# A change to a kernel

A Trainium2 kernel in Tile. Each change is traced through the code before it is run; then its result is given, and at the end why.

## The inputs

From the reference program:

~~~python
kernel_name = 'mk_gnn_resnorm_d1_gnn_128_55a191'
def setup_inputs(seed: int = 0):
    np.random.seed(seed)
    _w = jnp.asarray
    def _rec_inputs():
        import jax
        import jax.numpy as jnp
        _gk = jax.random.key(seed)
        x = -1.785e-05 + 0.08841 * jax.random.normal(jax.random.fold_in(_gk, 1), (50000, 128), jnp.float32)
        _s = jax.random.randint(jax.random.fold_in(_gk, 2), (400000,), 0, 50000, jnp.int32)
        _d = jax.random.randint(jax.random.fold_in(_gk, 3), (400000,), 0, 50000, jnp.int32)
        _loop = jnp.arange(50000, dtype=jnp.int32)
        src = jnp.concatenate([_s, _d, _loop])
        dst = jnp.concatenate([_d, _s, _loop])
        _o = jnp.argsort(dst, stable=True)
        src = src[_o]
        dst = dst[_o]
        edge_type_16 = jax.random.randint(jax.random.fold_in(_gk, 12), (850000,), 0, 16, jnp.int32)
        return x, src, dst, edge_type_16
    x, src, dst, edge_type_16 = _rec_inputs()
    def _L0_gnn_setup():
        import jax, jax.numpy as jnp
        import numpy as np
        N_ENT = 50000
        N_REL = 16
        N_BASES = 8
        H_DIM = 128
        N_EDGES = 800000
        def _rgcn_layer(h, src, dst, rel, basis, w_comp, loop_w, bias):
            W = jnp.einsum('rb,bio->rio', w_comp, basis)
            seg = dst.astype(jnp.int32) * N_REL + rel.astype(jnp.int32)
            agg = jax.ops.segment_sum(h[src], seg, num_segments=N_ENT * N_REL)
            agg = agg.reshape(N_ENT, N_REL, -1)
            msg = jnp.einsum('nri,rio->no', agg, W)
            out = msg + h @ loop_w + bias
            return jax.nn.relu(out)
        key = jax.random.key(seed)
        ks = jax.random.split(key, 12)
        s = 1.0 / np.sqrt(H_DIM)
        inp = {'entity_emb': jax.random.normal(ks[0], (N_ENT, H_DIM), jnp.float32) * s, 'basis1': jax.random.normal(ks[1], (N_BASES, H_DIM, H_DIM), jnp.float32) * s, 'w_comp1': jax.random.normal(ks[2], (N_REL, N_BASES), jnp.float32) * (1.0 / np.sqrt(N_BASES)), 'loop_w1': jax.random.normal(ks[3], (H_DIM, H_DIM), jnp.float32) * s, 'bias1': jnp.zeros((H_DIM,), jnp.float32), 'basis2': jax.random.normal(ks[4], (N_BASES, H_DIM, H_DIM), jnp.float32) * s, 'w_comp2': jax.random.normal(ks[5], (N_REL, N_BASES), jnp.float32) * (1.0 / np.sqrt(N_BASES)), 'loop_w2': jax.random.normal(ks[6], (H_DIM, H_DIM), jnp.float32) * s, 'bias2': jnp.zeros((H_DIM,), jnp.float32), 'src': jax.random.randint(ks[7], (N_EDGES,), 0, N_ENT, jnp.int32), 'dst': jax.random.randint(ks[8], (N_EDGES,), 0, N_ENT, jnp.int32), 'rel_type': jax.random.randint(ks[9], (N_EDGES,), 0, N_REL, jnp.int32)}
        return inp
    _L0_gnn_all = _L0_gnn_setup()
    _L0_gnn_in = {k: v for k, v in _L0_gnn_all.items() if k in ('basis1', 'w_comp1', 'loop_w1', 'bias1', 'basis2', 'w_comp2', 'loop_w2', 'bias2', )}
    del _L0_gnn_all
    return {
        "x": x,
        "src": src,
        "dst": dst,
        "edge_type_16": edge_type_16,
        "L0_gnn_basis1": _L0_gnn_in["basis1"],
        "L0_gnn_w_comp1": _L0_gnn_in["w_comp1"],
        "L0_gnn_loop_w1": _L0_gnn_in["loop_w1"],
        "L0_gnn_bias1": _L0_gnn_in["bias1"],
        "L0_gnn_basis2": _L0_gnn_in["basis2"],
        "L0_gnn_w_comp2": _L0_gnn_in["w_comp2"],
        "L0_gnn_loop_w2": _L0_gnn_in["loop_w2"],
        "L0_gnn_bias2": _L0_gnn_in["bias2"],
    }
~~~

## The kernel

This version passes the check below. Parts that the changes do not touch are left out, as marked.

~~~python
from contextlib import ExitStack
import concourse.bass as bass
import concourse.tile as tile
from concourse import mybir
from concourse._compat import with_exitstack
from concourse.bass import ds
F32 = mybir.dt.float32
I32 = mybir.dt.int32
BF16 = mybir.dt.bfloat16
U8 = mybir.dt.uint8
U16 = mybir.dt.uint16
AF = mybir.ActivationFunctionType
OP = mybir.AluOpType
AX = mybir.AxisListType
PSUM = bass.MemoryType.PSUM
DRAM = bass.MemoryType.DRAM
P = 128
EPR = 850000
ROW = 10
WN = 12
K = P // WN
S = K * WN
RUN = 672
HALF = K // 2
LIVE = HALF * P
BITS = 6
# ... lines 27 to 32 stand in the diff
GATHERS = 6
EPS = 1e-5
BANK = 512
def divisor(n, most):
    return max(d for d in range(1, most + 1) if n % d == 0)
@with_exitstack
def tile_rgcn_resnorm(
    ctx: ExitStack,
    tc: tile.TileContext,
    x: bass.AP,
    edges: bass.AP,
    row_last: bass.AP,
    basis1: bass.AP,
    w_comp1: bass.AP,
    loop_w1: bass.AP,
    bias1: bass.AP,
    basis2: bass.AP,
    w_comp2: bass.AP,
    loop_w2: bass.AP,
    bias2: bass.AP,
    out: bass.AP,
):
    nc = tc.nc
# ... lines 56 to 71 stand in the diff
    consts = ctx.enter_context(tc.tile_pool(name="consts", bufs=1))
    ps_c = ctx.enter_context(tc.tile_pool(name="ps_c", bufs=1, space=PSUM))
    col = consts.tile([P, P], F32, name="col")
    nc.gpsimd.iota(col, pattern=[[1, P]], base=0, channel_multiplier=0, allow_small_or_imprecise_dtypes=True)
    part = consts.tile([P, 1], F32, name="part")
    nc.gpsimd.iota(part, pattern=[[0, 1]], base=0, channel_multiplier=1, allow_small_or_imprecise_dtypes=True)
    ident = consts.tile([P, P], F32, name="ident")
    nc.vector.tensor_scalar(ident, col, part, None, op0=OP.is_equal)
    fixed = ps_c.tile([P, BANK // P, P], F32, name="fixed")
    grid, apart = fixed[:, 0, :], fixed[:, 1, :]
    nc.vector.tensor_copy(grid, col)
    nc.vector.tensor_scalar(apart, col, -1.0, part, op0=OP.mult, op1=OP.add)
    eps = consts.tile([P, 1], F32, name="eps")
    nc.vector.memset(eps, EPS)
    COMP, BASIS, LOOP, BIAS, EACH = [], [], [], [], []
    its_rel = consts.tile([P, 1], F32, name="its_rel")
    its_rel1 = consts.tile([P, 1], F32, name="its_rel1")
    def weighed():
        steps = consts.tile([P, AT - 1], F32, name="steps")
        nc.gpsimd.iota(
            steps, pattern=[[NR, AT - 1]], base=NR, channel_multiplier=0, allow_small_or_imprecise_dtypes=True
        )
        passed = consts.tile([P, AT - 1], F32, name="passed")
        nc.vector.tensor_scalar(passed, steps, part, None, op0=OP.is_le)
        its_tile = consts.tile([P, 1], F32, name="its_tile")
        nc.vector.tensor_reduce(its_tile, passed, AX.X, OP.add)
        nc.vector.scalar_tensor_tensor(its_rel, its_tile, float(-NR), part, op0=OP.mult, op1=OP.add)
        nc.vector.tensor_scalar(its_rel1, its_rel, 1.0, None, op0=OP.add)
# ... lines 100 to 103 left out
        ):
# ... lines 105 to 119 left out
            nc.scalar.dma_start(
                ec, bass.AP(tensor=w_comp.tensor, offset=w_comp.offset, ap=[[0, AT], [NB, NR], [1, NB]])
            )
            each = consts.tile([P, AT, NB], F32, name=f"each{n}")
            nc.vector.tensor_tensor(
                each,
                ec[:, None, :].to_broadcast([P, AT, NB]),
                one_tile[:, :, None].to_broadcast([P, AT, NB]),
                op=OP.mult,
            )
            EACH.append(each)
    ps_a = ctx.enter_context(tc.tile_pool(name="ps_a", bufs=2, space=PSUM))
    ps_o = ctx.enter_context(tc.tile_pool(name="ps_o", bufs=1, space=PSUM))
    ps_n = ctx.enter_context(tc.tile_pool(name="ps_n", bufs=1, space=PSUM))
    ps_m = ctx.enter_context(tc.tile_pool(name="ps_m", bufs=1, space=PSUM))
    ps_h = ctx.enter_context(tc.tile_pool(name="ps_h", bufs=1, space=PSUM))
    def gather(to, of, idx):
        nc.gpsimd.indirect_dma_start(
            out=to, out_offset=None, in_=of, in_offset=bass.IndirectOffsetOnAxis(ap=idx, axis=0)
        )
    def turned(h, m, sb):
        tp = ps_o.tile([P, D], F32, name="po")
        nc.tensor.transpose(tp[:, :m], h, ident[:m, :m])
        hT = sb.tile([P, P], F32, name="hT")
        nc.scalar.copy(hT[:, :m], tp[:, :m])
        return hT[:, :m]
# ... lines 146 to 160 stand in the diff
    bit = fixed[:, 2:, :].rearrange("p a b -> p (a b)").bitcast(I32)
    spread = [consts.tile([HALF, S], F32, name=f"spread{h}") for h in range(2)]
    within = consts.tile([P, 1], F32, name="within")
    odd_i = consts.tile([P, 1], I32, name="odd_i")
# ... lines 165 to 170 stand in the diff
    nc.vector.memset(squares, 0.0)
    nc.vector.memset(picked, 0.0)
    def set_up(pool):
        for h in range(2):
            nc.gpsimd.iota(
                spread[h],
                pattern=[[1, S]],
                base=-h * HALF * WN,
                channel_multiplier=-WN,
                allow_small_or_imprecise_dtypes=True,
            )
            ahead = pool.tile([HALF, S], F32, name="ahead")
            nc.vector.tensor_scalar(ahead, spread[h], 0.0, None, op0=OP.is_ge)
            nc.vector.scalar_tensor_tensor(spread[h], spread[h], float(WN), ahead, op0=OP.is_lt, op1=OP.mult)
        later = pool.tile([HALF, 1], F32, name="later")
        nc.vector.tensor_scalar(later, part[:HALF], float(HALF), None, op0=OP.add)
        po = ps_o.tile([P, D], F32, name="po")
        nc.tensor.matmul(po[:S, :1], spread[0], part[:HALF], start=True, stop=False)
        nc.tensor.matmul(po[:S, :1], spread[1], later, start=False, stop=True)
        nc.vector.scalar_tensor_tensor(within[:S], po[:S, :1], float(-WN), part[:S], op0=OP.mult, op1=OP.add)
        yield
        none = pool.tile([P, NL // P], I32, name="none")
# ... lines 193 to 239 stand in the diff
        at = j * E + first
        if whole:
            nc.sync.dma_start(
                to[:whole], bass.AP(tensor=edges.tensor, offset=edges.offset + at, ap=[[step, whole], [1, length]])
            )
        for row in range(whole, P):
            left = min(E - first - row * step, length)
            if left > 0:
                nc.sync.dma_start(
                    to[row : row + 1, :left],
                    bass.AP(tensor=edges.tensor, offset=edges.offset + at + row * step, ap=[[left, 1], [1, left]]),
                )
    def closed_up(word, low, last, bits, wanted=None):
        for b in range(bits):
            step = 1 << b
            end = last - step
            if wanted is not None:
                end = min(end, wanted + (1 << bits) - (2 << b))
            for a in range(0, end, 2 * P):
                k = min(2 * P, end - a)
                nc.vector.tensor_scalar(
                    bit[:, :k], word[:, a + step : a + step + k], 1 << low + b, None, op0=OP.bitwise_and
                )
                moved = nc.vector.copy_predicated(word[:, a : a + k], bit[:, :k], word[:, a + step : a + step + k])
            yield moved
    def runs(g, pool, asked):
        r0 = g * P
        m = min(P, R - r0)
        word = pool.tile([P, RUN], I32, name="word")
        d_i = pool.tile([P, RUN + 1], I32, name="d_i")
# ... lines 270 to 278 left out
        s_i = pool.tile([P, RUN], I32, name="s_i")
        if ends:
            nc.vector.memset(s_i, 0)
        read(0, s_i, r0 * RUN, RUN, RUN)
        halves = word.bitcast(U16).rearrange("p (e h) -> p e h", h=2)
        quarters = word.bitcast(U8).rearrange("p (e q) -> p e q", q=4)
        first = pool.tile([P, 1], F32, name="run_first")
        nc.vector.tensor_copy(first, d_i[:, 0:1])
        k_f = pool.tile([P, RUN], F32, name="k_f")
        nc.vector.tensor_scalar(k_f, d_i[:, :RUN], first, None, op0=OP.subtract)
        filled = nc.scalar.copy(quarters[:, :, 3], r_i)
        loop = pool.tile([P, RUN], F32, name="loop_f")
        nc.vector.tensor_tensor(loop, d_i[:, 1:], d_i[:, :RUN], op=OP.subtract)
        nc.vector.scalar_tensor_tensor(quarters[:, :, 2], loop, 0.0, k_f, op0=OP.is_equal, op1=OP.mult)
        loops = pool.tile([P, 1], F32, name="loops")
        nc.vector.tensor_tensor(loops, d_i[:, RUN:], d_i[:, 0:1], op=OP.subtract)
        taken = pool.tile([P, 1], F32, name="taken")
        if ends:
            nc.vector.tensor_scalar(taken, part, float(m - 1), float(RUN), op0=OP.is_lt, op1=OP.mult)
            some = pool.tile([P, 1], F32, name="some")
            nc.vector.tensor_scalar(
                some, part, float(m - 1), float(min(RUN, E - (r0 + m - 1) * RUN)), op0=OP.is_equal, op1=OP.mult
            )
            nc.vector.tensor_add(taken, taken, some)
# ... lines 303 to 370 stand in the diff
        nc.vector.scalar_tensor_tensor(
            k_f, loop, 1.0, loop, op0=OP.mult, op1=OP.mult, accum_out=squares[:, g : g + 1]
        )
        yield
        itself = s_i.bitcast(F32)
        nc.vector.tensor_tensor(itself, s_i, d_i[:, :RUN], op=OP.is_equal)
        yield
        nc.vector.scalar_tensor_tensor(
# ... lines 379 to 395 stand in the diff
        word = pool.tile([P, RUN], I32, name="l_word")
        halves = word.bitcast(U16).rearrange("p (e h) -> p e h", h=2)
        nc.scalar.activation(halves[:, :, 0], r_i, AF.Identity, bias=1.0)
        nc.vector.tensor_tensor(k_f, place, k_f, op=OP.subtract)
        yield
        nc.vector.tensor_tensor(halves[:, :, 1], k_f, loop, op=OP.mult)
        yield
        yield from closed_up(word, 16, RUN, LBITS, LK)
        rel = pool.tile([P, LK], I32, name="l_rel")
        nc.vector.scalar_tensor_tensor(
            rel, col[:, :LK], loops, halves[:, :LK, 0], op0=OP.is_lt, op1=OP.mult
# ... lines 407 to 420 stand in the diff
            out_offset=bass.IndirectOffsetOnAxis(ap=to[:m], axis=0),
            in_=rel[:m],
# ... lines 423 to 429 stand in the diff
        total = ps_o.tile([P, D], F32, name="po")
        nc.tensor.matmul(total[:1, :2], ones[:, 0:1], pick, start=True, stop=True)
# ... lines 432 to 438 stand in the diff
        st = sb.tile([P, 6], F32, name="st")
        nc.vector.bn_stats(st[:m], t)
        mv = sb.tile([P, 2], F32, name="mv")
        nc.vector.bn_aggr(mv[:m], st[:m])
        sd = sb.tile([P, 1], F32, name="sd")
        nc.scalar.activation(sd[:m], mv[:m, 1:2], AF.Sqrt, bias=eps[:m])
        rs = sb.tile([P, 1], F32, name="rs")
        nc.vector.reciprocal(rs[:m], sd[:m])
        nm = sb.tile([P, 1], F32, name="nm")
        nc.vector.scalar_tensor_tensor(nm[:m], mv[:m, 0:1], -1.0, rs[:m], op0=OP.mult, op1=OP.mult)
        o = sb.tile([P, D], F32, name="o")
        nc.scalar.activation(o[:m], t, AF.Identity, bias=nm[:m], scale=rs[:m])
        return o
    def chunked():
        with (
            tc.tile_pool(name="pr", bufs=1) as pr,
            tc.tile_pool(name="hp", bufs=2) as hp,
            tc.tile_pool(name="sb", bufs=3) as sb,
        ):
            def at(c):
                return nc.values_load(
                    base_i[0:1, c : c + 1],
                    engines=[mybir.EngineType.SP],
                    min_val=0,
                    max_val=N - P,
                    skip_runtime_bounds_check_because="bases are clamped to N - P, and no node is below 0",
                )
            def weights(c, n):
                rel = hp.tile([P, LIVE], U8, name="rel")
                nc.sync.dma_start(
                    rel,
                    bass.AP(tensor=REL.tensor, offset=REL.offset + 2 * c * LIVE, ap=[[LIVE, AT], [0, NR], [1, LIVE]]),
                )
                is_rel = hp.tile([P, LIVE], F32, name="is_rel")
                nc.vector.tensor_scalar(is_rel, rel, its_rel, None, op0=OP.is_equal)
                yield
                pm = ps_m.tile([P, AT * PER * NB], F32, name="pm")
                of = pm.rearrange("e (t j) -> e t j", t=AT)
                for j in range(PER):
                    nc.tensor.matmul(
                        of[:, :, j * NB : (j + 1) * NB],
                        is_rel[:, j * P : (j + 1) * P],
                        EACH[n],
                        start=True,
                        stop=True,
                    )
                yield pm.rearrange("e (t b) -> e t b", b=NB)
            def loop_weights(i, n):
                m = min(AT, NT - i) * NR
                rel = hp.tile([P, 2, P], I32, name="lrel")
                for h in range(2):
                    nc.sync.dma_start(
                        rel[:m, h, :],
                        bass.AP(
                            tensor=LREL.tensor,
                            offset=LREL.offset + h * NL + i * P,
                            ap=[[P, m // NR], [0, NR], [1, P]],
                        ),
                    )
                is_rel = hp.tile([P, 2, P], F32, name="is_l")
                nc.vector.tensor_scalar(is_rel[:m], rel[:m], its_rel1[:m], None, op0=OP.is_equal)
                yield
                po = ps_o.tile([P, D], F32, name="po")
                for h in range(2):
                    nc.tensor.matmul(
                        po[:, : AT * NB], is_rel[:m, h, :], EACH[n][:m], start=h == 0, stop=h == 1
                    )
                lw = hp.tile([P, AT, NB], F32, name="lw")
                nc.scalar.copy(lw, po[:, : AT * NB].rearrange("e (t b) -> e t b", b=NB))
                yield lw
            def from_itself(i, of, n, lws):
# ... lines 510 to 535 left out
                po = ps_o.tile([P, D], F32, name="po")
# ... lines 537 to 551 left out
            def nodes_of(kept, c, k, st, n0, ls, xw, n):
# ... lines 553 to 557 left out
                nc.tensor.matmul(pn, own[: k * WN], st[: k * WN], start=True, stop=not c)
                if c:
                    shift = sb.tile([P, P], F32, name="shift")
                    nc.vector.tensor_scalar(shift, apart, dist[:, c - 1 : c], None, op0=OP.is_equal)
# ... lines 562 to 564 left out
                if c < C - 1:
                    kept = sb.tile([P, D], F32, name="kept")
                    nc.scalar.copy(kept, pn)
                if n == 0:
                    h = sb.tile([P, D], F32, name="h")
                    nc.scalar.activation(h, a, AF.Relu)
                    nc.sync.dma_start(H1[ds(n0, P), :], h)
                else:
                    t = sb.tile([P, D], F32, name="t")
                    nc.vector.scalar_tensor_tensor(t, a, 0.0, xw, op0=OP.max, op1=OP.add)
                    nc.sync.dma_start(out[ds(n0, P), :], normed(t, P, sb))
                return kept
            def done(steps):
                for _ in steps:
                    pass
            def asked(c):
# ... lines 581 to 605 stand in the diff
                def hot_of(c, pm):
                    own = hp.tile([P, K, WN], F32, name="own")
                    nc.vector.tensor_tensor(
                        own[:, : ks(c)],
                        grid[:, None, :WN].to_broadcast([P, ks(c), WN]),
                        key[:, c * K : c * K + ks(c), None].to_broadcast([P, ks(c), WN]),
                        op=OP.is_equal,
                    )
                    hot = hp.tile([P, K, NB, WN], F32, name="hot")
                    nc.vector.tensor_tensor(
                        hot[:, : ks(c)],
                        pm[:, c % Q * K : c % Q * K + ks(c), :, None].to_broadcast([P, ks(c), NB, WN]),
                        own[:, : ks(c), None, :].to_broadcast([P, ks(c), NB, WN]),
                        op=OP.mult,
                    )
                    return hot
                def loaded(n0):
                    ls = sb.tile([P, D], F32, name="ls_of")
                    nc.sync.dma_start(ls, L[n][ds(n0, P), :])
                    xw = None
                    if n:
                        xw = sb.tile([P, D], F32, name="xw")
                        nc.sync.dma_start(xw, x[ds(n0, P), :])
                    return ls, xw
# ... lines 630 to 648 stand in the diff
                        pm = next(weigh)
                        hot = hot_of(c, pm)
                    if c > 1:
                        kept = nodes_of(kept, c - 2, ks(c - 2), summed_up, base[2], *others, n)
                        others = loaded(base[1])
                    parts = own_parts[0] if own_parts else iter(())
                    next(parts, None)
                    aT = hp.tile([P, NB, S], F32, name="aT")
                    for k in range(0, ks(c), PER):
                        m = min(PER, ks(c) - k)
                        pa = ps_a.tile([P, BANK], F32, name="pa")
                        for i in range(m):
                            nc.tensor.matmul(
                                pa[:, i * NB * WN : (i + 1) * NB * WN],
# ... lines 663 to 667 left out
                        nc.scalar.copy(
                            aT[:, :, k * WN : (k + m) * WN].rearrange("d b (i w) -> d i b w", w=WN),
                            pa[:, : m * NB * WN].rearrange("d (i b w) -> d i b w", i=m, w=WN),
                        )
                        if k == 0:
                            next(parts, None)
                            if c:
                                summed_up = slots(c - 1, ks(c - 1), multiplied, n)
                            next(parts, None)
                    multiplied = aT
                    for parts in own_parts:
                        done(parts)
                    if c == 1:
                        others = loaded(base[1])
                    if c + 1 < C:
                        if (c + 1) % Q == 0:
                            pm = next(weigh)
                        hot = hot_of(c + 1, pm)
                        if c + 2 < C and (c + 2) % Q == 0:
                            weigh = weights(c + 2, n)
                            next(weigh)
                        own_parts = []
                        for i in own_nodes(c + 1):
                            own_parts.append(from_itself(i, of, n, lws))
                            if len(own_parts) == 1:
                                next(own_parts[0])
# ... lines 694 to 699 stand in the diff
                summed_up = slots(C - 1, ks(C - 1), multiplied, n)
                nodes_of(kept, C - 1, ks(C - 1), summed_up, base[0], *last, n)
            ordered.close()
    def summed():
        L1 = dram.tile([N, D], F32, name="L1")
        L2 = dram.tile([N, D], F32, name="L2")
        with tc.tile_pool(name="io", bufs=2) as io, tc.tile_pool(name="sbf", bufs=2) as sb:
            before = io.tile([P, P], F32, name="before", bufs=1)
            nc.vector.tensor_scalar(before, col, part, None, op0=OP.is_lt)
            def components(rl, p, n):
                hot = sb.tile([P, ROW, NR], F32, name="hot")
                nc.vector.tensor_tensor(
                    hot[:p],
                    col[:p, None, :NR].to_broadcast([p, ROW, NR]),
                    rl[:, :, None].to_broadcast([p, ROW, NR]),
                    op=OP.is_equal,
                )
                each = sb.tile([P, ROW, NB, NR], F32, name="each", bufs=1)
                nc.vector.tensor_tensor(
                    each[:p],
                    hot[:p, :, None, :].to_broadcast([p, ROW, NB, NR]),
                    COMP[n].rearrange("p r b -> p b r")[:p, None, :, :].to_broadcast([p, ROW, NB, NR]),
                    op=OP.mult,
# ... lines 723 to 755 left out
            def added(h, n, L):
                def block(r0, p):
# ... lines 758 to 765 left out
                    to = io.tile([P, ROW], I32, name="to_f")
# ... lines 767 to 770 left out
                    for e in range(ROW):
# ... lines 772 to 775 left out
                        for b in range(NB):
                            if b % (BANK // D) == 0:
                                mb = ps_a.tile([P, BANK], F32, name="pa")
# ... lines 779 to 785 left out
                            of = mb[:p, b % (BANK // D) * D : (b % (BANK // D) + 1) * D]
# ... lines 787 to 791 left out
                        at = tf[:p, e : e + 1]
                        tp = ps_o.tile([P, D], F32, name="po")
# ... lines 794 to 811 left out
                        nc.gpsimd.indirect_dma_start(
                            out=L,
                            out_offset=bass.IndirectOffsetOnAxis(ap=write[:p, 0:1], axis=0),
                            in_=new[:p],
                            in_offset=None,
# ... lines 817 to 837 left out
        nc.dram_tensor(name, a.shape, mybir.dt.from_np(a.dtype), kind="ExternalInput").ap()
# ... lines 839 to 844 left out
def laid_out(inputs):
    import numpy as np
    src, dst, rel = (np.asarray(inputs[k]).reshape(-1, EPR) for k in ("src", "dst", "edge_type_16"))
# ... lines 848 to 859 left out
~~~

## The check

Each version is built for the chip and then run in the instruction-level simulator with its race detector on. The run must end, and the outputs must be finite and agree with the reference within bounds. A version can fail by a data race, a semaphore race, a deadlock, NaN or inf, wrong values, a read of memory that it has not written, or a refusal by the build. The simulator fills memory that was never written with NaN and refuses most reads of bytes that still belong to an earlier tile. Tile gives a tile its slot at its first write; tiles of one tag take their slots in the order in which the code first writes them, while other ready work may be reordered; a deadlock over slots is found when the kernel is built.

## Change 1, to the kernel above

~~~diff
--- before.py
+++ after.py
@@ -27,6 +27,7 @@
 LK = 64
 LBITS = 10
 AHEAD = 4
+FETCH = 2
 AT = 8
 PER = 5
 Q = AT // 2
@@ -56,16 +57,22 @@
     N, D = x.shape
     NR, NB = w_comp1.shape
     E = edges.shape[1] // 3
-    R = -(-E // RUN)
-    C = -(-R // 2)
+    R, M = -(-E // RUN), E - N
+    C = -(-M // (K * P))
     NG, NT = -(-R // P), -(-N // P)
-    assert D == P and N >= P and edges.shape[0] == 1 and AT * NR == P and PER * NB * WN <= BANK and AT * PER * NB <= BANK and PER == HALF and S <= P and C >= 4 and N <= 1 << 16 and E % ROW == 0
+    ROWS = list(range(0, 2 * C, P)) if 2 * C <= P else [0, *range(P - 8, 2 * C, P)]
+    NP = NG * P * LIVE
+    def needed(j):
+        end = min(2 * C, ROWS[j + 1] if j + 1 < len(ROWS) else 2 * C) * LIVE
+        return min(NG - 1, -(-(end + LIVE) * E // (M * RUN * P)) - 1) if j else 0
+    assert D == P and N >= P and edges.shape[0] == 1 and AT * NR == P and PER * NB * WN <= BANK and AT * PER * NB <= BANK and PER == HALF and S <= P and C >= 4 and M > 0 and RUN - LK // 2 == LIVE and 2 * C <= NG * P and N <= 1 << 16 and E % ROW == 0
     full, rest = divmod(N, P)
     U = divisor(full, 15)
     assert E < 1 << 24 and 2 * N < 1 << 24
     dram = ctx.enter_context(tc.tile_pool(name="dram", bufs=1, space=DRAM))
     H1 = dram.tile([N, D], F32, name="H1")
-    REL = dram.tile([NG * P, LIVE], U8, name="REL")
+    FULL = dram.tile([2 * NP, 2], I32, name="FULL")
+    REL = dram.tile([2 * C + AT, LIVE], U8, name="REL")
     NL = -(-(N + LK) // P) * P
     LREL = dram.tile([2 * NL, 1], I32, name="LREL")
     L = [dram.tile([N, D], F32, name=f"L{n}") for n in range(2)]
@@ -146,15 +153,20 @@
     def column(j, first, ap):
         return bass.AP(tensor=edges.tensor, offset=edges.offset + j * E + first, ap=ap)
     rows = [consts.tile([P, K, D], F32, name=f"g{i}") for i in range(GATHERS)]
-    src = consts.tile([P, NG * P * HALF], I32, name="src")
-    key = consts.tile([P, NG * P * HALF], BF16, name="key")
+    src = consts.tile([P, 2 * C * HALF], I32, name="src")
+    key = consts.tile([P, 2 * C * HALF], BF16, name="key")
     base_i = consts.tile([1, C], I32, name="base_i")
     dist = consts.tile([P, C], F32, name="dist")
-    slot = consts.tile([P, NG * P // 2], F32, name="slot")
+    slot = consts.tile([P, C], F32, name="slot")
+    first_of = consts.tile([1, C], F32, name="first_of")
+    base1 = consts.tile([1, C], F32, name="base1")
+    minus = consts.tile([1, S], F32, name="minus")
+    nothing = consts.tile([P, LIVE, 2], I32, name="nothing")
+    apart_by = consts.tile([P, 1], F32, name="apart_by")
     bad = consts.tile([1, 1], I32, name="bad")
     squares = consts.tile([P, NG], F32, name="squares")
     odd = consts.tile([P, 1], F32, name="odd")
-    picked = consts.tile([P, 5 * NG + 3], F32, name="picked")
+    picked = consts.tile([P, 5 * NG + len(ROWS) + 3], F32, name="picked")
     ones = consts.tile([P, max(LIVE, C)], F32, name="ones")
     place = consts.tile([P, RUN], F32, name="place")
     place64 = consts.tile([P, LIVE], F32, name="place64")
@@ -165,6 +177,9 @@
     nc.gpsimd.iota(odd_i, pattern=[[0, 1]], base=0, channel_multiplier=1)
     nc.vector.tensor_scalar(odd_i, odd_i, 1, None, op0=OP.bitwise_and)
     nc.vector.tensor_copy(odd, odd_i)
+    nc.vector.tensor_scalar(apart_by, odd, float(NP), None, op0=OP.mult)
+    nc.vector.memset(minus, -1.0)
+    nc.vector.memset(nothing, 0)
     nc.vector.memset(ones, 1.0)
     nc.gpsimd.iota(place, pattern=[[1, RUN]], base=0, channel_multiplier=0, allow_small_or_imprecise_dtypes=True)
     nc.gpsimd.iota(place64, pattern=[[64, LIVE]], base=0, channel_multiplier=0, allow_small_or_imprecise_dtypes=True)
@@ -193,47 +208,6 @@
         nc.vector.memset(none, 0)
         for h in range(2):
             nc.sync.dma_start(LREL[h * NL : (h + 1) * NL].rearrange("(p k) o -> p (k o)", p=P), none)
-        first = pool.tile([1, C], I32, name="first")
-        with nc.allow_non_contiguous_dma(reason="one word in two runs"):
-            nc.sync.dma_start(first, column(1, 0, [[1, 1], [2 * RUN, C], [1, 1]]))
-        base1 = pool.tile([1, C], F32, name="base1")
-        nc.vector.tensor_scalar(base1, first, float(N - P), None, op0=OP.min)
-        nc.vector.tensor_copy(base_i, base1)
-        off = pool.tile([1, C], F32, name="off")
-        nc.vector.memset(off[:, C - 1 :], 0.0)
-        nc.vector.tensor_tensor(off[:, : C - 1], base1[:, 1:], base1[:, : C - 1], op=OP.subtract)
-        yield
-        for c0 in range(0, C, D):
-            k = min(D, C - c0)
-            po = ps_o.tile([P, D], F32, name="po")
-            nc.tensor.matmul(po[:, :k], ones[0:1, :P], off[:, c0 : c0 + k], start=True, stop=True)
-            nc.vector.tensor_copy(dist[:, c0 : c0 + k], po[:, :k])
-        yield
-        nc.vector.memset(off, float(N - 1))
-        nc.vector.tensor_copy(off[:, : C - 1], first[:, 1:])
-        nc.vector.tensor_tensor(off, off, base1, op=OP.subtract)
-        nc.vector.scalar_tensor_tensor(
-            off, off, float(P - 1), ones[0:1, :C], op0=OP.is_le, op1=OP.mult, accum_out=picked[0:1, 5 * NG : 5 * NG + 1]
-        )
-        in_time = pool.tile([1, C], F32, name="in_time")
-        nc.gpsimd.iota(
-            in_time,
-            pattern=[[P * NT // C, C]],
-            base=P * AHEAD - P,
-            channel_multiplier=0,
-            allow_small_or_imprecise_dtypes=True,
-        )
-        nc.vector.tensor_tensor(off, base1, in_time, op=OP.subtract)
-        nc.vector.scalar_tensor_tensor(
-            off,
-            off,
-            0.0,
-            ones[0:1, :C],
-            op0=OP.is_le,
-            op1=OP.mult,
-            accum_out=picked[0:1, 5 * NG + 1 : 5 * NG + 2],
-        )
-        nc.vector.tensor_scalar(picked[0:1, 5 * NG + 2 :], first[:, 0:1], 0.0, None, op0=OP.is_equal)
         yield
     def read(j, to, first, step, length):
         whole = max(0, min(P, (E - length - first) // step + 1))
@@ -303,68 +277,32 @@
             nc.vector.tensor_tensor(taken, taken, loops, op=OP.subtract)
         else:
             nc.vector.tensor_scalar(taken, loops, -1.0, float(RUN), op0=OP.mult, op1=OP.add)
-        nc.vector.tensor_scalar(taken, taken, 64.0, -64.0, op0=OP.mult, op1=OP.add)
+        to = pool.tile([P, 1], F32, name="to")
+        nc.vector.scalar_tensor_tensor(to, part, float(RUN), first, op0=OP.mult, op1=OP.subtract)
+        nc.vector.tensor_scalar(to, to, float(r0 * RUN), 0.0, op0=OP.add, op1=OP.max)
+        to_i = pool.tile([P, 1], I32, name="to_i")
+        nc.vector.scalar_tensor_tensor(to_i, to, float(NP - LIVE), apart_by, op0=OP.min, op1=OP.add)
+        for h in range(2):
+            nc.sync.dma_start(
+                FULL[h * NP + r0 * LIVE : h * NP + (r0 + P) * LIVE].rearrange("(p e) w -> p e w", e=LIVE), nothing
+            )
         yield filled
         yield from closed_up(word, 16, RUN, BITS)
-        srcf = pool.tile([P, LIVE], F32, name="srcf")
-        nc.scalar.copy(srcf, halves[:, :LIVE, 0])
-        t0 = r0 * HALF
-        def put(of, to):
-            at = to[:, t0 : t0 + P * HALF].rearrange("e (r k) -> e k r", k=HALF)
-            for k0 in range(0, HALF, BANK // P):
-                m = min(BANK // P, HALF - k0)
-                tp = ps_a.tile([P, BANK], F32, name="pa")
-                for k in range(m):
-                    nc.tensor.transpose(tp[:, k * P : (k + 1) * P], of[:, (k0 + k) * P : (k0 + k + 1) * P], ident)
-                nc.scalar.copy(at[:, k0 : k0 + m, :], tp[:, : m * P].rearrange("e (k r) -> e k r", r=P))
-        if g == 0:
-            put(srcf, src)
-        begin = pool.tile([P, HALF], F32, name="begin")
-        tiles = quarters[:, :LIVE, 2].rearrange("p (k e) -> p k e", e=P)
-        nc.vector.tensor_copy(begin, tiles[:, :, 0])
-        keyf = pool.tile([P, LIVE], F32, name="keyf")
-        nc.vector.tensor_tensor(
-            keyf.rearrange("p (k e) -> p k e", e=P),
-            tiles,
-            begin[:, :, None].to_broadcast([P, HALF, P]),
-            op=OP.subtract,
-        )
-        nc.vector.scalar_tensor_tensor(keyf, place64, taken, keyf, op0=OP.subtract, op1=OP.max)
-        rel8 = pool.tile([P, LIVE], U8, name="rel8")
-        nc.scalar.copy(rel8, quarters[:, :LIVE, 3])
-        nc.sync.dma_start(REL[r0 : r0 + P], rel8)
-        yield
-        if g:
-            put(srcf, src)
-        put(keyf, key)
-        yield
-        low = pool.tile([P, 1], I32, name="low")
-        nc.vector.memset(low, N)
-        with nc.allow_non_contiguous_dma(reason="one word in two runs"):
-            if m // 2:
-                nc.sync.dma_start(low[: m // 2 * 2], column(1, r0 * RUN, [[2 * RUN, m // 2], [0, 2], [1, 1]]))
-            if m % 2:
-                nc.sync.dma_start(low[m - 1 : m], column(1, (r0 + m - 1) * RUN, [[1, 1], [1, 1]]))
-        least = pool.tile([P, 1], F32, name="least")
-        nc.vector.tensor_scalar(least, low, float(N - P), None, op0=OP.min)
-        nc.vector.tensor_tensor(least, d_i[:, 0:1], least, op=OP.subtract)
-        nc.vector.tensor_scalar(begin, begin, least, None, op0=OP.add)
-        po = ps_o.tile([P, D], F32, name="po")
-        nc.tensor.transpose(po[:HALF, :], begin, ident)
-        offs = pool.tile([HALF, P], F32, name="offs")
-        nc.scalar.copy(offs, po[:HALF, :])
-        yield
-        po = ps_o.tile([P, D], F32, name="po")
-        for h in range(2):
-            nc.tensor.matmul(
-                po[:S, : P // 2],
-                spread[h],
-                offs.rearrange("k (c h) -> k c h", h=2)[:, :, h],
-                start=h == 0,
-                stop=h == 1,
-            )
-        nc.vector.tensor_scalar(
-            slot[:S, g * P // 2 : (g + 1) * P // 2], po[:S, : P // 2], within[:S], None, op0=OP.add
+        full = pool.tile([P, LIVE, 2], I32, name="full")
+        real = pool.tile([P, LIVE], F32, name="real")
+        nc.vector.tensor_scalar(real, place[:, :LIVE], taken, None, op0=OP.is_lt)
+        nc.vector.tensor_tensor(full[:, :, 0], halves[:, :LIVE, 0], real, op=OP.mult)
+        both = pool.tile([P, LIVE], F32, name="both")
+        nc.vector.scalar_tensor_tensor(
+            both, quarters[:, :LIVE, 3], float(1 << 16), quarters[:, :LIVE, 2], op0=OP.mult, op1=OP.add
+        )
+        nc.vector.scalar_tensor_tensor(full[:, :, 1], both, first, real, op0=OP.add, op1=OP.mult)
+        yield
+        nc.gpsimd.indirect_dma_start(
+            out=FULL,
+            out_offset=bass.IndirectOffsetOnAxis(ap=to_i, axis=0),
+            in_=full.rearrange("p e w -> p (e w)"),
+            in_offset=None,
         )
         yield
         yield from loops_of(g, pool, m, d_i, k_f, r_i, loop, loops, asked)
@@ -379,17 +317,19 @@
             itself, loop, 1.0, itself, op0=OP.is_equal, op1=OP.mult, accum_out=picked[:, 5 * g : 5 * g + 1]
         )
         yield
-        nc.vector.scalar_tensor_tensor(
-            k_f[:, :LIVE],
-            keyf,
-            float(WN - 1),
-            ones[:, :LIVE],
-            op0=OP.is_le,
-            op1=OP.mult,
-            accum_out=picked[:, 5 * g + 1 : 5 * g + 2],
+        nc.vector.tensor_scalar(
+            picked[:, 5 * g + 1 : 5 * g + 2], taken, float(LIVE), None, op0=OP.is_le
         )
         nc.vector.tensor_scalar(
             picked[:, 5 * g + 2 : 5 * g + 3], loops, float((1 << BITS) - 1), None, op0=OP.is_le
+        )
+        before = [ROWS[j + 1] for j in range(len(ROWS) - 1) if needed(j) < g]
+        nc.vector.tensor_scalar(
+            picked[0:1, 5 * g + 3 : 5 * g + 4],
+            d_i[0:1, 0:1],
+            float(r0 * RUN - max(before, default=0) * LIVE),
+            None,
+            op0=OP.is_le,
         )
         yield
     def loops_of(g, pool, m, d_i, k_f, r_i, loop, loops, asked):
@@ -407,14 +347,7 @@
         )
         to = pool.tile([P, 1], I32, name="l_to")
         nc.vector.scalar_tensor_tensor(to, odd, float(NL), d_i[:, 0:1], op0=OP.mult, op1=OP.add)
-        if g == NG - 1:
-            fine = pool.tile([P, 1], F32, name="fine")
-            nc.vector.tensor_scalar(fine, part, float(m - 1), float(LK), op0=OP.is_ge, op1=OP.mult)
-            nc.vector.tensor_add(fine, fine, loops)
-        else:
-            fine = loops
-        nc.vector.tensor_scalar(picked[:, 5 * g + 3 : 5 * g + 4], fine, float(LK // 2), None, op0=OP.is_ge)
-        nc.vector.tensor_scalar(picked[0:1, 5 * g + 4 : 5 * g + 5], d_i[0:1, 0:1], float(asked), None, op0=OP.is_ge)
+        nc.vector.tensor_scalar(picked[0:1, 5 * g + 4 : 5 * g + 5], d_i[0:1, 0:1], float(asked()), None, op0=OP.is_ge)
         yield
         nc.gpsimd.indirect_dma_start(
             out=LREL,
@@ -423,7 +356,116 @@
             in_offset=None,
         )
         yield
+    def rows_of(j, pool):
+        r0 = ROWS[j]
+        m = (ROWS[j + 1] if j + 1 < len(ROWS) else 2 * C) - r0
+        parts = pool.tile([P, 2, LIVE, 2], I32, name="parts")
+        for h in range(2):
+            nc.sync.dma_start(
+                parts[:m, h],
+                FULL[h * NP + r0 * LIVE : h * NP + (r0 + m) * LIVE].rearrange("(p e) w -> p e w", e=LIVE),
+            )
+        srcf = pool.tile([P, LIVE], F32, name="srcf")
+        nc.vector.tensor_tensor(srcf[:m], parts[:m, 0, :, 0], parts[:m, 1, :, 0], op=OP.add)
+        node = pool.tile([P, LIVE], I32, name="node")
+        nc.vector.tensor_tensor(node[:m], parts[:m, 0, :, 1], parts[:m, 1, :, 1], op=OP.add)
+        halves = node.bitcast(U16).rearrange("p (e h) -> p e h", h=2)
+        yield
+        def put(of, to):
+            at = to[:, r0 * HALF : (r0 + m) * HALF].rearrange("e (r k) -> e k r", k=HALF)
+            for k0 in range(0, HALF, BANK // P):
+                n = min(BANK // P, HALF - k0)
+                tp = ps_a.tile([P, BANK], F32, name="pa")
+                for k in range(n):
+                    nc.tensor.transpose(
+                        tp[:, k * P : k * P + m], of[:m, (k0 + k) * P : (k0 + k + 1) * P], ident[:m, :m]
+                    )
+                t = tp[:, : n * P].rearrange("e (k r) -> e k r", r=P)[:, :, :m]
+                if to is src:
+                    placed = nc.vector.tensor_scalar(at[:, k0 : k0 + n, :], t, float(N - 1), None, op0=OP.min)
+                else:
+                    placed = nc.scalar.copy(at[:, k0 : k0 + n, :], t)
+            return placed
+        placed = put(srcf, src)
+        begin = pool.tile([P, HALF], F32, name="begin")
+        tiles = halves[:m, :, 0].rearrange("p (k e) -> p k e", e=P)
+        nc.vector.tensor_copy(begin[:m], tiles[:, :, 0])
+        keyf = pool.tile([P, LIVE], F32, name="keyf")
+        nc.vector.tensor_tensor(
+            keyf[:m].rearrange("p (k e) -> p k e", e=P),
+            tiles,
+            begin[:m, :, None].to_broadcast([m, HALF, P]),
+            op=OP.subtract,
+        )
+        if (r0 + m) * LIVE > M:
+            last = pool.tile([P, 1], F32, name="last")
+            nc.vector.tensor_scalar(
+                last, part, -64.0 * LIVE, 64.0 * (M - 1 - r0 * LIVE), op0=OP.mult, op1=OP.add
+            )
+            nc.vector.scalar_tensor_tensor(
+                keyf[:m], place64[:m], last[:m], keyf[:m], op0=OP.subtract, op1=OP.max
+            )
+        rel8 = pool.tile([P, LIVE], U8, name="rel8")
+        nc.scalar.copy(rel8[:m], halves[:m, :, 1])
+        nc.sync.dma_start(REL[r0 : r0 + m], rel8[:m])
+        yield placed
+        put(keyf, key)
+        yield
+        po = ps_o.tile([P, D], F32, name="po")
+        nc.tensor.transpose(po[:HALF, :m], begin[:m], ident[:m, :m])
+        offs = pool.tile([HALF, P], F32, name="offs")
+        nc.scalar.copy(offs[:, :m], po[:HALF, :m])
+        c0, cs = r0 // 2, m // 2
+        half = offs[:, :m].rearrange("k (c h) -> k c h", h=2)
+        nc.vector.tensor_copy(first_of[:, c0 : c0 + cs], half[0:1, :, 0])
+        nc.vector.tensor_scalar(base1[:, c0 : c0 + cs], half[0:1, :, 0], float(N - P), None, op0=OP.min)
+        nc.vector.tensor_copy(base_i[:, c0 : c0 + cs], base1[:, c0 : c0 + cs])
+        a, b = max(c0 - 1, 0), c0 + cs - 1
+        off = pool.tile([1, P], F32, name="off")
+        nc.vector.tensor_tensor(off[:, : b - a], base1[:, a + 1 : b + 1], base1[:, a:b], op=OP.subtract)
+        yield
+        po = ps_o.tile([P, D], F32, name="po")
+        for h in range(2):
+            nc.tensor.matmul(po[:S, :cs], spread[h], half[:, :, h], start=h == 0, stop=False)
+        nc.tensor.matmul(po[:S, :cs], minus, base1[:, c0 : c0 + cs], start=False, stop=True)
+        nc.vector.tensor_scalar(slot[:S, c0 : c0 + cs], po[:S, :cs], within[:S], None, op0=OP.add)
+        yield
+        po = ps_o.tile([P, D], F32, name="po")
+        nc.tensor.matmul(po[:, : b - a], ones[0:1, :P], off[:, : b - a], start=True, stop=True)
+        nc.vector.tensor_copy(dist[:, a:b], po[:, : b - a])
+        yield
+        nc.vector.scalar_tensor_tensor(
+            srcf[:m],
+            keyf[:m],
+            float(WN - 1),
+            ones[:m, :LIVE],
+            op0=OP.is_le,
+            op1=OP.mult,
+            accum_out=picked[:m, 5 * NG + j : 5 * NG + j + 1],
+        )
+        yield
     def count_up(pool):
+        last = 5 * NG + len(ROWS)
+        off = pool.tile([1, C], F32, name="off_all")
+        nc.vector.memset(off, float(N - 1))
+        nc.vector.tensor_copy(off[:, : C - 1], first_of[:, 1:])
+        nc.vector.tensor_tensor(off, off, base1, op=OP.subtract)
+        nc.vector.scalar_tensor_tensor(
+            off, off, float(P - 1), ones[0:1, :C], op0=OP.is_le, op1=OP.mult, accum_out=picked[0:1, last : last + 1]
+        )
+        in_time = pool.tile([1, C], F32, name="in_time")
+        nc.gpsimd.iota(
+            in_time,
+            pattern=[[P * NT // C, C]],
+            base=P * AHEAD - P,
+            channel_multiplier=0,
+            allow_small_or_imprecise_dtypes=True,
+        )
+        nc.vector.tensor_tensor(off, base1, in_time, op=OP.subtract)
+        nc.vector.scalar_tensor_tensor(
+            off, off, 0.0, ones[0:1, :C], op0=OP.is_le, op1=OP.mult, accum_out=picked[0:1, last + 1 : last + 2]
+        )
+        nc.vector.tensor_scalar(picked[0:1, last + 2 :], first_of[:, 0:1], 0.0, None, op0=OP.is_equal)
         pick = pool.tile([P, 2], F32, name="pick")
         nc.vector.tensor_reduce(pick[:, 0:1], squares, AX.X, OP.add)
         nc.vector.tensor_reduce(pick[:, 1:2], picked, AX.X, OP.add)
@@ -432,7 +474,7 @@
         off = pool.tile([1, 2], F32, name="off2")
         nc.vector.tensor_scalar(off[:, 0:1], total[:1, 0:1], float(N), None, op0=OP.not_equal)
         nc.vector.tensor_scalar(
-            off[:, 1:2], total[:1, 1:2], float(E + NG * (2 * P + 1) + 2 * C + 1), None, op0=OP.not_equal
+            off[:, 1:2], total[:1, 1:2], float(E + 2 * NG * (P + 1) + 2 * C + 1), None, op0=OP.not_equal
         )
         nc.vector.tensor_tensor(bad, off[:, 0:1], off[:, 1:2], op=OP.max)
     def normed(t, m, sb):
@@ -581,25 +623,40 @@
                 return min(NT, -(-(c + 1) * NT // C) + AHEAD)
             def asked_by(c):
                 return min(NT, -(-asked(c) // AT) * AT) * P
+            now = [0]
             rest_of_set_up = set_up(pr)
             next(rest_of_set_up)
-            first_runs = runs(0, pr, 0)
+            first_runs = runs(0, pr, lambda: 0)
             filled = next(first_runs)
-            for _ in range(BITS):
-                closed = next(first_runs)
-            next(first_runs)
+            for _ in range(BITS + 2):
+                next(first_runs)
+            first_rows = rows_of(0, pr)
+            next(first_rows)
+            placed = next(first_rows)
             beginning = ExitStack()
-            beginning.enter_context(tc.issue_after(closed.ins))
+            beginning.enter_context(tc.issue_after(placed.ins))
             with tc.issue_after(filled.ins):
                 weighed()
-            next(first_runs)
             done(rest_of_set_up)
-            some = ()
+            done(first_rows)
+            ready = [0]
+            def later_rows():
+                g = 0
+                for j in range(1, len(ROWS)):
+                    while g < needed(j):
+                        g += 1
+                        yield from runs(g, pr, lambda: asked_by(min(C - 1, now[0] + 2)))
+                    yield from rows_of(j, pr)
+                    ready[0] = j
+                while g < NG - 1:
+                    g += 1
+                    yield from runs(g, pr, lambda: asked_by(min(C - 1, now[0] + 2)))
+            coming = later_rows()
             ordered = ExitStack()
-            ordered.enter_context(tc.manual_schedule(engines={mybir.EngineType.PE}))
+            ordered.enter_context(tc.manual_schedule(engines={mybir.EngineType.PE, mybir.EngineType.Pool}))
             for n, of in enumerate((x, H1)):
                 kept, summed_up, multiplied, lws = None, None, None, []
-                base, ks = [at(0), None, None], lambda c: HALF * min(2, R - 2 * c)
+                base, ks = [at(0), None, None], lambda c: min(K, -(-M // P) - c * K)
                 own_parts = []
                 def own_nodes(c):
                     return range(asked(c - 1) if c > 1 else 0, asked(c) if c else 0)
@@ -630,19 +687,17 @@
                 weigh = weights(0, n)
                 next(weigh)
                 for c in range(C):
-                    if n == 0:
-                        g, i = divmod(c, P // 2)
-                        if i == 2 and g + 1 < NG:
-                            some = runs(g + 1, pr, asked_by(min(C - 1, g * P // 2 + P // 4)))
-                        next(some, None) if some else None
-                        if i == P // 2 - 10:
-                            done(some)
-                            some = ()
+                    now[0] = c
+                    if n == 0 and c:
+                        next(coming, None)
+                        while ready[0] + 1 < len(ROWS) and 2 * min(C, c + FETCH + 4) > ROWS[ready[0] + 1]:
+                            next(coming)
                     if c:
                         base = [at(c)] + base[:2]
+                    for to in range(0 if c == 0 else c + FETCH, min(C, c + FETCH + 1)):
+                        for k in range(ks(to)):
+                            gather(rows[(n * C + to) % GATHERS][:, k, :], of, src[:, to * K + k : to * K + k + 1])
                     g = rows[(n * C + c) % GATHERS]
-                    for k in range(ks(c)):
-                        gather(g[:, k, :], of, src[:, c * K + k : c * K + k + 1])
                     if c == 0:
                         if n == 0:
                             done(first_runs)
@@ -694,6 +749,7 @@
                     if n == 0 and c == 3:
                         beginning.close()
                     if n == 0 and c == C - 1:
+                        done(coming)
                         count_up(pr)
                 last = loaded(base[0])
                 kept = nodes_of(kept, C - 2, ks(C - 2), summed_up, base[1], *others, n)
~~~

### Trace

1. The hunks, in order.
- `FETCH = 2`: gather look-ahead.
- Sizes: `M`, new `C`, `ROWS`, `NP`, `needed`; DRAM `FULL` new, `REL` reshaped to `[2*C+AT, LIVE]`.
- consts: `src`, `key`, `slot`, `picked` resized; `first_of`, `base1`, `minus`, `nothing`, `apart_by` new, the last three initialised.
- `set_up`: base and dist block removed.
- `runs`: zeroes `FULL`, packs `full`, scatters it; transposes removed; checks in `picked` changed.
- `loops_of`: one check removed, `asked()` called.
- `rows_of` new: reads `FULL`; writes `src`, `key`, `REL`, `slot`, `dist`, bases; PSUM tags `pa`, `po`.
- `count_up`: checks moved in, new total.
- `chunked`: generator driving, Pool added to `manual_schedule`, `ks`, gathers into `rows` ahead.

2. Numbers. K=10, S=120, HALF=5, LIVE=640, E=850000, M=800000. R=1265, C=625, NG=10, NT=391. 2C=1250 ≤ 1280 and RUN−32=640, so the assert holds. ROWS=[0,120,248,...,1144], ten entries; the last has m=106. NP=819200. `ks(c)=min(10, 6250−10c)` is 10 for every c up to 624. needed(1): (248·640+640)·850000/(800000·86016)=1.97, ceiling 2, so 1. needed(8): 732800 gives 9.05, so 9. needed(9) is clamped to 9. In general needed(j)=j.

3. Scatter index. After the stable sort, each node's self loop is its last edge. Before edge i with dst d there are d loops, so i−d non-loop edges precede it. `to = part*RUN − first + r0*RUN` is that count. `min(to, NP−LIVE)` plus `apart_by` (0 or NP) keeps index+640 rows inside 2·NP. All values are below 2^24. Padding partitions of group 9 (p ≥ 113) depend on `d_i`'s fill, in lines 270 to 278, which are left out. If filled with N, p=113 gives 850080−50000=800080, beyond M.

4. Do two rows of one scatter overlap? A run holds about 672/17≈39.5 loops, so `taken`≈632. Rows of equal parity start about 1265 apart and each writes 640, so they are disjoint. Padding rows: p=113 writes 800080..800720, p=127 starts at 809488 < 818560, no clamp, spacing 1344. Disjoint. The tail of each row is zero through `real`, so the sum of both halves in `rows_of` recovers each edge once. `taken ≤ 640` needs 32 loops or more. The spread is about 39.5·√(16/289/39.5·…)≈1.5, so 32 lies five deviations off. The last real run has 850000−1264·672=592 edges, well under.

5. Does a later zeroing wipe scattered data? Group g zeroes rows [g·81920, (g+1)·81920) of each half. Group g−1's scatter ends near (g·128)·632.5+640 = g·80960+640, below g·81920 for g≥1 (81600 < 81920). Group g's scatter starts near g·80960, inside a region zeroed earlier. `out=FULL` names the whole tile, so Tile orders zeroing before scatter and scatter before the reads. All ten groups zero the whole of `FULL`. The margin at g=1 is 320 entries, of which the last 8 or so of the row are zeros; the spread of first over 86016 edges is about √5060·0.24≈17 nodes. Closed.

6. Does `rows_of(j)` read only finished rows? j=0 reads up to 120·640=76800; group 0 fills up to about 80960. j=1 reads to 158720; groups 0 and 1 fill to 161900. j=8 reads to 732160 after group 9. j=7 reads to 1016·640=650240; needed(7): 650880·850000/6.88128e10=8.04, so 8, and step 2's "needed(j)=j" is corrected: j=6 gives 568960→7.03, so 7; j=5 gives 487040→6.016, so 6; j=4 gives 405120→5.004, so 5; j=3 gives 323200→3.99, so 3, filled to 4·80960=323840 against 322560. Every read lies within zeroed regions. The check `first ≤ r0*RUN − ROWS·LIVE`: g=4 gives 344064−322560=21504 against about 20240. g=1 gives 9216 against 5060. Holds.

7. Packing. Word 1 = rel·65536 + k + first ≤ 15·65536+49999 < 2^24, exact in fp32. Low U16 half is the node, high half the relation. `(r0+m)*LIVE > M` is 800000 > 800000, false, so `last` is not built and every slot is real. `slot = begin − base1 + within`, through `minus` [1,S] as a third matmul in one group on `po[:S,:cs]`, start on the first only. Contraction sizes 5, 5, 1 all start at partition 0, the same row tile.

8. `dist`: j=0 writes 0..58, j=1 writes 59..122, j=9 writes 571..623. `nodes_of` reads `c−1` ≤ 623. `b−a` ≤ 64 fits `off`. The reader of chunk c runs at iteration c+2, after the forcing loop has built rows past 2(c+6).

9. The count. Per group: self loops (sum N), 128, 128, 1, 1. Rows: M. `count_up`: C, C, 1. Total N+M+NG·258+2C+1, equal to `E + 2*NG*(P+1) + 2*C + 1`. The `asked` check: group 1 starts at c=1; `asked_by` is evaluated within some twenty chunks, asked≈18 tiles, rounded to 24·128=3072 ≤ 5060. It holds.

10. `REL` reads. `weights(c, n)` loads `ap=[[LIVE, AT], [0, NR], [1, LIVE]]` from row 2c: rows 2c..2c+7, with c a multiple of Q=4. Mid-run, `weights(c+2)` reads up to row 2c+11; the forcing loop covers 2(c+6)=2c+12 > ROWS[next], so any block starting below 2c+12 is written. The last call: at c=622, (c+2)%4=0 and 624<625, so `weights(624)` reads rows 1248..1255. `REL` has 1258 rows, so this is in bounds. Who writes rows 1250..1255? The only writer is `nc.sync.dma_start(REL[r0 : r0 + m], rel8[:m])`, and the last block has r0=1144, m=106, ending at row 1249. The removed `REL[r0 : r0 + P]` covered all 1280 rows. Rows 1250..1255 are therefore read without a write. They feed `is_rel` partitions 32..127, and `EACH` masks them into tiles t≥2 of `pm`, which chunk 624 (c%Q=0, tiles 0 and 1 of rows) does not use. `is_equal` gives 0 or 1, so no NaN arises from U8 bytes. The values stay correct; the read itself is of unwritten DRAM.

11. Gathers. At c, chunk c+2 goes to `rows[(c+2)%6]`, last read by chunk c−4's matmuls, earlier in program order. At n=1, c=0 uses 625%6=1,2,3, gathering from `H1` after all its writes are traced. `src` for c+2 is built by then. Manual order on Pool follows trace order, where each scatter follows its producers; no cycle is visible in the printed lines. `next(coming)` only runs while blocks remain.

12. Operands and space. Transposes write fp32 to `pa`; `tensor_scalar` reads one PSUM input. `parts` (10 KiB), `full` and `nothing` (5 KiB each) add about 25 KiB; the total cannot be formed, since pools' contents are left out.

13. Weighing. The certain finding is step 10: six rows of `REL` are loaded unwritten at chunk 624. The simulator fills unwritten memory with NaN and refuses stale tile bytes; for a U8 DRAM tile the fill is ordinary bytes, and those bytes reach only unused columns. A refusal remains possible. Below it rank space at build and ordering under the Pool schedule. The riskiest access is that load, closed for values by the `EACH` mask. The forecast is a pass, with a refused read next.

Verdict before the run: it passes the check (chance of passing: 56 in 100).

### Result

The version was refused by the build.

~~~text
AssertionError: integer add on dt.int32: both inputs are broadcast or strided along the free dim; the exact integer add streams one of them contiguously — copy one to a contiguous tile first
  line 899, in build: tile_rgcn_resnorm(tc, *args)
  line 885, in tile_rgcn_resnorm: chunked()
  line 634, in chunked: next(first_rows)
  line 371, in rows_of: nc.vector.tensor_tensor(node[:m], parts[:m, 0, :, 1], parts[:m, 1, :, 1], op=OP.add)
~~~

## Trying a fix

The build refuses the add that writes `node` in `rows_of`. Both inputs, `parts[:m, 0, :, 1]` and `parts[:m, 1, :, 1]`, are I32 and take the second word of two, so each steps two words along the free dim; the output is I32 too. That combination is the exact integer add, which needs one contiguous input. Change 1 brought the line in. The add into `srcf` has the same strides but an F32 output, and the build went past it. No other printed add has two I32 inputs and an I32 output. A repair needs the same sum without that form. Step 7 bounds the packed word below 2^24, so an F32 sum is exact: allocating `keyf` earlier gives it a place, and a copy puts it into `node`.

~~~diff
--- before.py
+++ after.py
@@ -369,5 +369,7 @@
         nc.vector.tensor_tensor(srcf[:m], parts[:m, 0, :, 0], parts[:m, 1, :, 0], op=OP.add)
         node = pool.tile([P, LIVE], I32, name="node")
-        nc.vector.tensor_tensor(node[:m], parts[:m, 0, :, 1], parts[:m, 1, :, 1], op=OP.add)
+        keyf = pool.tile([P, LIVE], F32, name="keyf")
+        nc.vector.tensor_tensor(keyf[:m], parts[:m, 0, :, 1], parts[:m, 1, :, 1], op=OP.add)
+        nc.vector.tensor_copy(node[:m], keyf[:m])
         halves = node.bitcast(U16).rearrange("p (e h) -> p e h", h=2)
         yield
@@ -391,5 +393,4 @@
         tiles = halves[:m, :, 0].rearrange("p (k e) -> p k e", e=P)
         nc.vector.tensor_copy(begin[:m], tiles[:, :, 0])
-        keyf = pool.tile([P, LIVE], F32, name="keyf")
         nc.vector.tensor_tensor(
             keyf[:m].rearrange("p (k e) -> p k e", e=P),
~~~

The new add has the form that `srcf` already got through the build, and the copy converts exact whole numbers to I32. `keyf` is only allocated earlier, so no space is added; its later overwrite waits for the copy. What remains is whatever the refusal hid: the space total, the Pool order with gathers and scatters, and the load of `REL` rows 1250 to 1255, which no line writes. These keep the outcome only somewhat better than even. Chance of passing: 57 in 100.

The patched version was refused by the build.

~~~text
ValueError: Not enough space for pool "sb" with 24.46875 kb per partition, max_allocated=0 in MemoryType.SB. There was 19.78125 kb per partition left
  Pool allocated at kernel.py:499
  line 914, in kernel: nc = build(arrays)
  line 900, in build: tile_rgcn_resnorm(tc, *args)
~~~

### A second try, on top of the first

The run shows the first fault gone: tracing went through the add, and a space fault that it hid now shows. Pool `sb` wants 24.46875 kb and 19.78125 kb are left, so 4.6875 kb are missing; step 12 could not form that total. Change 1 set it off with `nothing`, `full`, `parts` and other tiles. In `runs`, `real` and `both` are last read when `full` is packed. In `rows_of`, `srcf` and `keyf` are first written later, and end before the next `runs`. Each is `[P, LIVE]` F32, 2.5 kb, so sharing two names frees 5 kb without touching the layout. Step 10's unwritten `REL` rows are on the check's list too; `set_up` can zero them from `none`.

~~~diff
--- before.py
+++ after.py
@@ -209,4 +209,5 @@
         for h in range(2):
             nc.sync.dma_start(LREL[h * NL : (h + 1) * NL].rearrange("(p k) o -> p (k o)", p=P), none)
+        nc.sync.dma_start(REL[2 * C :], none.bitcast(U8)[:AT, :LIVE])
         yield
     def read(j, to, first, step, length):
@@ -290,8 +291,8 @@
         yield from closed_up(word, 16, RUN, BITS)
         full = pool.tile([P, LIVE, 2], I32, name="full")
-        real = pool.tile([P, LIVE], F32, name="real")
+        real = pool.tile([P, LIVE], F32, name="srcf")
         nc.vector.tensor_scalar(real, place[:, :LIVE], taken, None, op0=OP.is_lt)
         nc.vector.tensor_tensor(full[:, :, 0], halves[:, :LIVE, 0], real, op=OP.mult)
-        both = pool.tile([P, LIVE], F32, name="both")
+        both = pool.tile([P, LIVE], F32, name="keyf")
         nc.vector.scalar_tensor_tensor(
             both, quarters[:, :LIVE, 3], float(1 << 16), quarters[:, :LIVE, 2], op0=OP.mult, op1=OP.add
~~~

Sharing frees 5 kb against 4.6875 kb, a margin of 0.3125 kb. The eight calls to `next` bring group 0 past its scatter before `rows_of(0, pr)` starts, and `later_rows` runs the generators one after another, so no shared slot is wanted while its old tile still has uses ahead. `none` has 392 words per partition, enough for 640 bytes. Slot order under the manual Pool schedule and races on `FULL` remain untested, so a pass is only somewhat likelier than not. Chance of passing: 60 in 100.

The patched version passed the check.

The runs confirm both causes: the build got past the add, then past `sb`, and the check passed, though the patched version was not run on a chip. It cures both refusals and keeps the change. It gives up `real` and `both` being written while the last `srcf` and `keyf` are in use. Sharing one slot between `full` and `parts` would free as much. Zeroing the `REL` rows was not tested alone.

## Why change 1 failed

The deciding rule comes from the message: an all-int32 add needs a contiguous input. Before the change no printed line added two int32 tensors into an int32 tile. The second rule lies behind the second message: every tile name here adds its `bufs` slots to its pool, and the pools open together in `chunked` share one partition's space.

On a chip. The build refuses this version, so no program exists and nothing reaches a chip.

The trace in hindsight. Step 12 was the place for operand legality. It covered only "Transposes write fp32 to `pa`; `tensor_scalar` reads one PSUM input" and never visited the two adds at the head of `rows_of`. Step 4 treated them as arithmetic only: "the sum of both halves in `rows_of` recovers each edge once". The declarations of `parts` and `node`, with the slices taken, should have stood as an open build risk.

Step 13 ranked space at build just below the `REL` load, and the second refusal bears that risk out, but it named no operand rule. It also called the unwritten `REL` read certain and still forecast a pass. No run settles whether such a read is tolerated, since the patched version writes those rows.

Step 4's spread formula is unfinished. Step 5 counts one row too many: the last row of group g−1 starts about 632 entries before g·80960 and ends near g·80960+8, so the margin at g=1 is about 950 entries, not 320; the conclusion stands. Step 12's three tiles add up to 20 KiB, not about 25. Step 9's `asked` is about 20 tiles rather than 18, which rounds to the same 24. Step 2's "needed(j)=j" is false for j=4 to 8, where it is j+1, as step 6 found; needed(9) comes to 9 without the clamp.

To carry over. When a change adds a VectorE `tensor_tensor` add whose inputs and output are all int32, check the free-dimension step of each input: the builder refuses it when both are strided or broadcast, as with slices of an interleaved `[..., 2]` tile.
